# Four-stage graph network on 2708 nodes with attention and layer normalization

A Trainium2 kernel in Tile, and a series of changes to it. Each change is traced through the code, then its result is given.

The kernel keeps 22 row blocks of 128 nodes in SBUF as `x[i]` and their projections as `z[i]`. In `project`, TensorE transposes `x[i]` and multiplies it by a weight; in `aggregate`, 11 groups of 256 adjacency rows are loaded in transposed form and each row block accumulates 22 matmuls in one PSUM tile, which an epilogue on VectorE and ScalarE combines with bias, residual and normalization. During the first `aggregate`, `count` and its closure also fill `rdeg` and `dis` from the loaded adjacency. Between the second and the last aggregation two attention layers compute scores against `wst`, a softmax with its row maximum, an adjacency mask and a weighted sum of `z`, alternating between two score buffers. The framework tracks every tile access, `saved` in DRAM included, and places the semaphores and slots.

## The inputs

The reference program's inputs, by name, type and shape:

~~~text
x: float32 [2708, 512]
adj: float32 [2708, 2708]
L0_gnn_W: float32 [512, 512]
L0_gnn_b: float32 [512]
L1_gnn_W: float32 [512, 512]
L1_gnn_b: float32 [512]
L2_gnn_W_stack: float32 [2, 512, 1024]
L3_gnn_W: float32 [8, 512, 64]
L3_gnn_b: float32 [8, 64]
~~~

## The kernel

This version passes the check below.

~~~python
from contextlib import ExitStack
import concourse.bass as bass
import concourse.tile as tile
from concourse import mybir
from concourse.masks import make_identity
from concourse._compat import with_exitstack
FP = mybir.dt.float32
BF = mybir.dt.bfloat16
AF = mybir.ActivationFunctionType
ALU = mybir.AluOpType
AX = mybir.AxisListType
PSUM = bass.MemoryType.PSUM
DRAM = bass.MemoryType.DRAM
P = 128
N = 2708
D = 512
NB = 22
NP = NB * P
DC = D // P
GW = 256
NG = NP // GW
CH = 452
CHUNKS = [(c, min(CH, N - c)) for c in range(0, N, CH)]
LN_EPS = 1e-5
DEG_EPS = 1e-8
SLOPE = 0.01
@with_exitstack
def kernel_body(
    ctx: ExitStack,
    tc: tile.TileContext,
    x_in: bass.AP,
    adj: bass.AP,
    adj_t: bass.AP,
    w0: bass.AP,
    b0: bass.AP,
    w1: bass.AP,
    b1: bass.AP,
    w2: bass.AP,
    w3: bass.AP,
    b3: bass.AP,
    out: bass.AP,
):
    nc = tc.nc
    const = ctx.enter_context(tc.tile_pool(name="const", bufs=1))
    wpool = ctx.enter_context(tc.tile_pool(name="wpool", bufs=1))
    rows = ctx.enter_context(tc.tile_pool(name="rows", bufs=4))
    turned = ctx.enter_context(tc.tile_pool(name="turned", bufs=3))
    small = ctx.enter_context(tc.tile_pool(name="small", bufs=4))
    ps_mm = ctx.enter_context(tc.tile_pool(name="ps_mm", bufs=3, space=PSUM))
    ps_tr = ctx.enter_context(tc.tile_pool(name="ps_tr", bufs=3, space=PSUM))
    ps_acc = ctx.enter_context(tc.tile_pool(name="ps_acc", bufs=2, space=PSUM))
    scratch = ctx.enter_context(tc.tile_pool(name="scratch", bufs=1, space=DRAM))
    ident = const.tile([P, P], FP, tag="ident", name="ident")
    make_identity(nc, ident)
    ones = const.tile([P, 1], FP, tag="ones", name="ones")
    nc.gpsimd.memset(ones, 1.0)
    ones_b = const.tile([P, 1], BF, tag="ones_b", name="ones_b")
    nc.gpsimd.memset(ones_b, 1.0)
    rdeg = const.tile([P, NB], FP, tag="rdeg", name="rdeg")
    dis = const.tile([P, NB], FP, tag="dis", name="dis")
    x = [const.tile([P, D], FP, tag=f"x{i}", name=f"x{i}") for i in range(NB)]
    z = [const.tile([P, D], FP, tag=f"z{i}", name=f"z{i}") for i in range(NB)]
    saved = scratch.tile([NP, D], FP, tag="saved", name="saved")
    for i in range(NB):
        nc.gpsimd.dma_start(x[i], x_in[bass.ts(i, P), :])
    def load_w(src, width, name):
        w = wpool.tile([P, DC, width], FP, tag="w", name=name)
        nc.gpsimd.dma_start(w, src.rearrange("(c p) f -> p c f", p=P))
        return w
    def rsqrt(dst, src, eps):
        v = small.tile([P, 1], FP, tag="rs_v", name="rs_v")
        y = small.tile([P, 1], FP, tag="rs_y", name="rs_y")
        t = small.tile([P, 1], FP, tag="rs_t", name="rs_t")
        nc.vector.tensor_scalar_add(v, src, eps)
        nc.scalar.activation(y, v, AF.Ln)
        nc.scalar.activation(y, y, AF.Exp, scale=-0.5)
        nc.vector.scalar_tensor_tensor(t, y, y, v, ALU.mult, ALU.mult)
        nc.vector.tensor_scalar(t, t, -0.5, 1.5, ALU.mult, ALU.add)
        nc.vector.tensor_mul(dst, y, t)
    def layernorm(dst, r):
        st = small.tile([P, 6], FP, tag="ln_st", name="ln_st")
        mv = small.tile([P, 2], FP, tag="ln_mv", name="ln_mv")
        rstd = small.tile([P, 1], FP, tag="ln_r", name="ln_r")
        nc.vector.bn_stats(st, r)
        nc.vector.bn_aggr(mv, st)
        rsqrt(rstd, mv[:, 1:2], LN_EPS)
        nc.vector.tensor_scalar(dst, r, mv[:, 0:1], rstd, ALU.subtract, ALU.mult)
    def transposed(src, name):
        ps = ps_tr.tile([P, DC, P], FP, tag="tr", name=f"tr_{name}")
        for c in range(DC):
            nc.tensor.transpose(ps[:, c, :], src[:, bass.ts(c, P)], ident)
        return ps
    def times_w(src, w, lo, name):
        ps = ps_mm.tile([P, D], FP, tag="mm", name=f"mm_{name}")
        for c in range(DC):
            nc.tensor.matmul(
                ps, src[:, c, :], w[:, c, lo : lo + D], start=(c == 0), stop=(c == DC - 1)
            )
        return ps
    def turn(i):
        ps = transposed(x[i], f"x{i}")
        xt = turned.tile([P, DC, P], FP, tag="t", name=f"xt{i}")
        nc.scalar.copy(xt, ps)
        return xt
    def project(w, scale):
        for i in range(NB):
            xt = turn(i)
            ps = times_w(xt, w, 0, f"z{i}")
            if scale is None:
                nc.scalar.copy(z[i], ps)
            else:
                nc.scalar.activation(z[i], ps, AF.Copy, scale=scale[:, i : i + 1])
    def count(g, at, ap):
        some = ap.tile([P, NB, GW], BF, tag="some", name=f"some{g}")
        part = ap.tile([P, GW], FP, tag="part", name=f"part{g}")
        nc.vector.tensor_scalar(some, at, 0.0, None, ALU.not_equal)
        nc.vector.tensor_reduce(part, at.rearrange("p c j -> p j c"), AX.X, ALU.add)
        def rest():
            for j in range(GW // P):
                i = g * (GW // P) + j
                ps = ps_mm.tile([P, 2], FP, tag="mm", name=f"deg{i}")
                for c in range(NB):
                    nc.tensor.matmul(
                        ps[:, 0:1],
                        some[:, c, bass.ts(j, P)],
                        ones_b,
                        start=(c == 0),
                        stop=(c == NB - 1),
                    )
                nc.tensor.matmul(ps[:, 1:2], part[:, bass.ts(j, P)], ones, start=True, stop=True)
                deg = small.tile([P, 2], FP, tag="deg", name=f"deg_sb{i}")
                nc.vector.tensor_copy(deg, ps)
                nc.vector.tensor_scalar_max(deg[:, 0:1], deg[:, 0:1], 1.0)
                nc.vector.reciprocal(rdeg[:, i : i + 1], deg[:, 0:1])
                rsqrt(dis[:, i : i + 1], deg[:, 1:2], DEG_EPS)
        return rest
    def aggregate(epilogue, bias, layer):
        with tc.tile_pool(name=f"adjt{layer}", bufs=2) as ap:
            bt = ap.tile([P, D], FP, tag="bias", name=f"bias{layer}", bufs=1)
            nc.gpsimd.dma_start(bt, bias.partition_broadcast(P))
            for g in range(NG):
                at = ap.tile([P, NB, GW], FP, tag="at", name=f"at{layer}_{g}")
                half = NB // 2
                nc.sync.dma_start(at[:, :half, :], adj_t[g, :, :half, :])
                nc.sync.dma_start(at[:, half:, :], adj_t[g, :, half:, :])
                degrees = count(g, at, ap) if layer == 0 else None
                for j in range(GW // P):
                    i = g * (GW // P) + j
                    acc = ps_acc.tile([P, D], FP, tag="acc", name=f"acc{layer}_{i}")
                    for c in range(NB):
                        nc.tensor.matmul(
                            acc,
                            at[:, c, bass.ts(j, P)],
                            z[c],
                            start=(c == 0),
                            stop=(c == NB - 1),
                        )
                    if degrees and j == 0:
                        degrees()
                    epilogue(i, acc, bt)
    def end0(i, acc, bt):
        r = rows.tile([P, D], FP, tag="row", name=f"r0_{i}")
        nc.vector.tensor_add(r, acc, z[i])
        nc.vector.scalar_tensor_tensor(r, r, rdeg[:, i : i + 1], z[i], ALU.mult, ALU.add)
        nc.vector.tensor_add(r, r, bt)
        nc.vector.scalar_tensor_tensor(r, r, 0.0, x[i], ALU.max, ALU.add)
        layernorm(x[i], r)
    project(load_w(w0, D, "w_0"), None)
    aggregate(end0, b0, 0)
    def end1(i, acc, bt):
        r = rows.tile([P, D], FP, tag="row", name=f"r1_{i}")
        nc.vector.scalar_tensor_tensor(r, acc, dis[:, i : i + 1], bt, ALU.mult, ALU.add)
        nc.vector.tensor_add(r, r, x[i])
        layernorm(x[i], r)
        nc.gpsimd.dma_start(saved[bass.ts(i, P), :], x[i])
    project(load_w(w1, D, "w_1"), dis)
    aggregate(end1, b1, 1)
    with tc.tile_pool(name="gat", bufs=1) as gat, tc.tile_pool(
        name="adjp", bufs=6
    ) as adjp, tc.tile_pool(name="etp", bufs=3) as etp:
        wst = gat.tile([P, DC, N], FP, tag="wst", name="wst")
        smat = [gat.tile([P, NP], FP, tag=f"s{k}", name=f"s{k}") for k in range(2)]
        for s in smat:
            nc.gpsimd.memset(s[:, N:], 0.0)
        def scores(i):
            s = smat[i % 2]
            mx = small.tile([P, len(CHUNKS)], FP, tag="mx", name=f"mx{i}")
            ps = transposed(z[i], f"wh{i}")
            wht = turned.tile([P, DC, P], FP, tag="t", name=f"wht{i}")
            nc.vector.tensor_copy(wht, ps)
            for k, (c0, cw) in enumerate(CHUNKS):
                sp = ps_mm.tile([P, D], FP, tag="mm", name=f"sp{i}_{k}")
                for c in range(DC):
                    nc.tensor.matmul(
                        sp[:, :cw],
                        wht[:, c, :],
                        wst[:, c, c0 : c0 + cw],
                        start=(c == 0),
                        stop=(c == DC - 1),
                    )
                nc.vector.tensor_scalar(
                    s[:, c0 : c0 + cw],
                    sp[:, :cw],
                    1.0,
                    None,
                    ALU.mult,
                    ALU.max,
                    accum_out=mx[:, k : k + 1],
                )
            return mx
        def softmax(i, mx):
            s = smat[i % 2]
            nmax = small.tile([P, 1], FP, tag="nmax", name=f"nmax{i}")
            den = small.tile([P, 1], FP, tag="den", name=f"den{i}")
            rden = small.tile([P, 1], FP, tag="rden", name=f"rden{i}")
            nc.vector.tensor_reduce(nmax, mx, AX.X, ALU.max, negate=True)
            nc.scalar.activation(s[:, :N], s[:, :N], AF.Exp, bias=nmax, accum_out=den)
            nc.vector.reciprocal(rden, den)
            for c0, cw in CHUNKS:
                a = adjp.tile([P, CH], FP, tag="a", name=f"gat_a{i}_{c0}")
                nc.sync.dma_start(a[:, :cw], adj[bass.ts(i, P), c0 : c0 + cw])
                nc.vector.tensor_mul(s[:, c0 : c0 + cw], s[:, c0 : c0 + cw], a[:, :cw])
            return rden
        def weigh(i):
            s = smat[i % 2]
            acc = ps_acc.tile([P, D], FP, tag="acc", name=f"acc2_{i}")
            groups = [list(range(c, min(c + 4, NB))) for c in range(0, NB, 4)]
            def turn_group(k):
                ps = ps_tr.tile([P, 4, P], FP, tag="tr", name=f"etr{i}_{k}")
                et = etp.tile([P, 4, P], FP, tag="et", name=f"et{i}_{k}")
                n = len(groups[k])
                for q, c in enumerate(groups[k]):
                    nc.tensor.transpose(ps[:, q, :], s[:, bass.ts(c, P)], ident)
                if k % 2:
                    nc.vector.tensor_copy(et[:, :n, :], ps[:, :n, :])
                else:
                    nc.scalar.copy(et[:, :n, :], ps[:, :n, :])
                return et
            et = turn_group(0)
            for k, group in enumerate(groups):
                ahead = turn_group(k + 1) if k + 1 < len(groups) else None
                for q, c in enumerate(group):
                    nc.tensor.matmul(
                        acc, et[:, q, :], z[c], start=(c == 0), stop=(c == NB - 1)
                    )
                et = ahead
            return acc
        def end2(i, acc, rden, last):
            r = rows.tile([P, D], FP, tag="row", name=f"r2_{i}")
            nc.vector.scalar_tensor_tensor(r, acc, rden, x[i], ALU.mult, ALU.add)
            if not last:
                nc.vector.scalar_tensor_tensor(x[i], r, SLOPE, r, ALU.mult, ALU.max)
                return
            before = rows.tile([P, D], FP, tag="before", name=f"xb{i}", bufs=2)
            nc.gpsimd.dma_start(before, saved[bass.ts(i, P), :])
            nc.vector.scalar_tensor_tensor(r, r, SLOPE, r, ALU.mult, ALU.max)
            nc.vector.tensor_add(r, r, before)
            layernorm(x[i], r)
        for layer in range(2):
            w = load_w(w2[layer], 2 * D, f"w_2{layer}")
            for i in range(NB):
                xt = turn(i)
                ws = rows.tile([P, D], FP, tag="row", name=f"ws{i}")
                nc.vector.tensor_copy(ws, times_w(xt, w, D, f"ws{i}"))
                nc.scalar.copy(z[i], times_w(xt, w, 0, f"wh{i}"))
                n = min(P, N - i * P)
                ps = transposed(ws, f"ws{i}")
                nc.vector.tensor_copy(wst[:, :, i * P : i * P + n], ps[:, :, :n])
            mx = scores(0)
            rden = softmax(0, mx)
            for i in range(NB):
                if i + 1 < NB:
                    mx = scores(i + 1)
                acc = weigh(i)
                end2(i, acc, rden, layer == 1)
                if i + 1 < NB:
                    rden = softmax(i + 1, mx)
    def end3(i, acc, bt):
        r = rows.tile([P, D], FP, tag="row", name=f"r3_{i}")
        nc.vector.tensor_add(r, acc, bt)
        nc.vector.tensor_add(r, r, x[i])
        o = rows.tile([P, D], FP, tag="row", name=f"o{i}")
        layernorm(o, r)
        n = min(P, N - i * P)
        nc.gpsimd.dma_start(out[i * P : i * P + n, :], o[:n, :])
    project(load_w(w3, D, "w_3"), None)
    aggregate(end3, b3, 3)
def kernel(
    x, adj, L0_gnn_W, L0_gnn_b, L1_gnn_W, L1_gnn_b, L2_gnn_W_stack, L3_gnn_W, L3_gnn_b
):
    import numpy as np
    import concourse.bacc as bacc
    from concourse.bass_utils import run_bass_kernel_spmd
    x, adj = np.asarray(x), np.asarray(adj)
    both = np.pad(adj, ((0, NP - N), (0, NP - N)))
    given = {
        "x": np.pad(x, ((0, NP - N), (0, 0))),
        "adj": np.pad(adj, ((0, NP - N), (0, 0))),
        "adj_t": both.reshape(NG, GW, NB, P).transpose(0, 3, 2, 1),
        "w0": L0_gnn_W,
        "b0": L0_gnn_b,
        "w1": np.asarray(L1_gnn_W).T,
        "b1": L1_gnn_b,
        "w2": L2_gnn_W_stack,
        "w3": np.asarray(L3_gnn_W).transpose(1, 0, 2).reshape(D, D),
        "b3": np.asarray(L3_gnn_b).reshape(D),
    }
    nc = bacc.Bacc("TRN2", target_bir_lowering=False, num_devices=1)
    arrays, args = {}, []
    for name, a in given.items():
        a = np.ascontiguousarray(a)
        arrays[f"in_{name}"] = a
        args.append(
            nc.dram_tensor(
                f"in_{name}", a.shape, mybir.dt.from_np(a.dtype), kind="ExternalInput"
            ).ap()
        )
    args.append(nc.dram_tensor("out", (N, D), FP, kind="ExternalOutput").ap())
    with tile.TileContext(nc) as tc:
        kernel_body(tc, *args)
    r = run_bass_kernel_spmd(nc, [arrays], core_ids=[0])
    return r.results[0]["out"]
~~~

## The check

Each version is built for the chip and then run in the instruction-level simulator with its race detector on. The run must end, and the outputs must be finite and agree with the reference within bounds. A version can fail by a data race (a PSUM bank conflict among them), a semaphore race, a deadlock, NaN or inf, wrong values, a read of memory that it has not written, or a refusal by the build. The simulator fills memory that was never written with NaN and refuses most reads of bytes that still belong to an earlier tile. Tile gives a tile its slot at its first write; tiles of one tag take their slots in the order in which the code first writes them, while other ready work may be reordered; a deadlock over slots is found when the kernel is built.

## Change 1, to the kernel above

~~~diff
--- before.py
+++ after.py
@@ -254,8 +254,7 @@
             before = rows.tile([P, D], FP, tag="before", name=f"xb{i}", bufs=2)
             nc.gpsimd.dma_start(before, saved[bass.ts(i, P), :])
             nc.vector.scalar_tensor_tensor(r, r, SLOPE, r, ALU.mult, ALU.max)
-            nc.vector.tensor_add(r, r, before)
-            layernorm(x[i], r)
+            nc.vector.tensor_add(x[i], r, before)
         for layer in range(2):
             w = load_w(w2[layer], 2 * D, f"w_2{layer}")
             for i in range(NB):
~~~

The change removes the `layernorm` call from the last-layer branch of `end2` and has `tensor_add` write the sum of `r` and `before` straight into `x[i]`. Two things are to be checked: whether `before` holds the rows that `end1` stored in `saved` when the sum is taken, and whether `x[i]` is the layer-normalized row when `turn` and `end3` read it in the last stage.

`end1` stores each block with `nc.gpsimd.dma_start(saved[bass.ts(i, P), :], x[i])`, 22 stores of 128 rows, and `end2` loads the same slice into `before`. `saved` and `before` are both tracked tiles, so the load waits for the store and the `tensor_add` waits for the load. The attention layers' writes to `x[i]` likewise wait until the store has read it. `before` holds the right rows.

`x[i]` now receives the plain sum of `r` and `before`. The remaining `layernorm` calls stand in `end0` and `end1`, which precede attention, and in `end3`, which writes `o`. So `turn` and `end3` read a raw sum where the kernel above gives them rows of mean 0 and variance 1.

`before` has mean 0, but `r` has its negative values shrunk by `SLOPE`, which moves the sum's mean off zero. Through `w3` that mean becomes a multiple of the column sums of `w3`, which differ by column and add up over the neighbours. The `layernorm` in `end3` removes one mean per row and leaves this in the output.

Verdict: it gives wrong values.

Result: the version gave wrong values.

~~~text
output 0 (2708, 512): relative error 7.369e-01 (under 2e-2 is asked for); farthest at (2648, 358): 0.042369384318590164 for -3.513352632522583
~~~

## Change 2, to the kernel above

~~~diff
--- before.py
+++ after.py
@@ -72,8 +72,8 @@
         y = small.tile([P, 1], FP, tag="rs_y", name="rs_y")
         t = small.tile([P, 1], FP, tag="rs_t", name="rs_t")
         nc.vector.tensor_scalar_add(v, src, eps)
-        nc.scalar.activation(y, v, AF.Ln)
-        nc.scalar.activation(y, y, AF.Exp, scale=-0.5)
+        nc.scalar.activation(t, v, AF.Sqrt)
+        nc.vector.reciprocal(y, t)
         nc.vector.scalar_tensor_tensor(t, y, y, v, ALU.mult, ALU.mult)
         nc.vector.tensor_scalar(t, t, -0.5, 1.5, ALU.mult, ALU.add)
         nc.vector.tensor_mul(dst, y, t)
@@ -102,8 +102,10 @@
         xt = turned.tile([P, DC, P], FP, tag="t", name=f"xt{i}")
         nc.scalar.copy(xt, ps)
         return xt
-    def project(w, scale):
+    def project(w, scale, normed=True):
         for i in range(NB):
+            if not normed:
+                layernorm(x[i], x[i])
             xt = turn(i)
             ps = times_w(xt, w, 0, f"z{i}")
             if scale is None:
@@ -254,8 +256,7 @@
             before = rows.tile([P, D], FP, tag="before", name=f"xb{i}", bufs=2)
             nc.gpsimd.dma_start(before, saved[bass.ts(i, P), :])
             nc.vector.scalar_tensor_tensor(r, r, SLOPE, r, ALU.mult, ALU.max)
-            nc.vector.tensor_add(r, r, before)
-            layernorm(x[i], r)
+            nc.vector.tensor_add(x[i], r, before)
         for layer in range(2):
             w = load_w(w2[layer], 2 * D, f"w_2{layer}")
             for i in range(NB):
@@ -283,7 +284,7 @@
         layernorm(o, r)
         n = min(P, N - i * P)
         nc.gpsimd.dma_start(out[i * P : i * P + n, :], o[:n, :])
-    project(load_w(w3, D, "w_3"), None)
+    project(load_w(w3, D, "w_3"), None, normed=False)
     aggregate(end3, b3, 3)
 def kernel(
     x, adj, L0_gnn_W, L0_gnn_b, L1_gnn_W, L1_gnn_b, L2_gnn_W_stack, L3_gnn_W, L3_gnn_b
~~~

The change computes the seed in `rsqrt` with `Sqrt` and `reciprocal`, and moves the layer normalization after the second attention layer from `end2` into `project` behind `normed=False`. Two things are to be checked: whether the in-place `layernorm(x[i], x[i])` precedes every read of `x[i]` by `turn` and `end3`, and whether `t` keeps the square root until `reciprocal` has read it.

`end2` writes `x[i]` with `nc.vector.tensor_add(x[i], r, before)`, and the rest of that layer reads `z`, `wst`, `smat` and other blocks of `x`, not this one; its own `turn(i)` calls all stand earlier. The call with `w3` passes `normed=False`, so each of the 22 trips traces `layernorm(x[i], x[i])` ahead of `turn(i)`. The tracked accesses make `bn_stats` wait for the sum and the transposes wait for the final `tensor_scalar`, which reads and writes each element in the same place. `end3` is traced after all 22 trips. The calls with `w0` and `w1` keep `normed=True`, so every block is normalized once.

`t` takes the root from `AF.Sqrt`, and `nc.vector.reciprocal(y, t)` reads it. The next write to `t` is the `scalar_tensor_tensor`, which needs `y` and so waits for `reciprocal` to finish. The Trainium skill, "ScalarE: Activation LUTs", gives the root a budget of 65536 ULP, about 0.8%. The refinement turns a relative error e into about 1.5e², or 1e-4, and the eps terms keep `v` above zero for an empty row.

Verdict: it passes the check.

Result: the version passed the check.

## Change 3, on top of change 2

~~~diff
--- before.py
+++ after.py
@@ -284,7 +284,7 @@
         layernorm(o, r)
         n = min(P, N - i * P)
         nc.gpsimd.dma_start(out[i * P : i * P + n, :], o[:n, :])
-    project(load_w(w3, D, "w_3"), None, normed=False)
+    project(load_w(w3, D, "w_3"), None)
     aggregate(end3, b3, 3)
 def kernel(
     x, adj, L0_gnn_W, L0_gnn_b, L1_gnn_W, L1_gnn_b, L2_gnn_W_stack, L3_gnn_W, L3_gnn_b
~~~

The change drops the argument `normed=False` from the `project` call with `w3`, so that call takes the default `normed=True`. Two things are to be checked: whether `x[i]` has been layer-normalized between the `tensor_add` in `end2` and its read by `turn`, and whether the `x[i]` that `end3` adds as the residual is the row the reference adds.

`end2` in the second attention layer ends with `nc.vector.tensor_add(x[i], r, before)`, a plain sum. In the version it starts from, the only normalization of that sum is `layernorm(x[i], x[i])` inside `project`, under `if not normed:`. The call is now `project(load_w(w3, D, "w_3"), None)`, so `normed` is `True`, the condition is false on all 22 trips, and each trip goes straight to `turn(i)`. The transposes therefore read raw sums: `before` is normalized, but `r` has its negative side shrunk by `SLOPE`, so a row has neither mean 0 nor variance 1.

`end3` adds the same tile with `nc.vector.tensor_add(r, r, x[i])`, so the residual is raw as well, where the kernel above adds a normalized row. The last `layernorm(o, r)` sees only the finished row. Each neighbour's own scale has by then entered the sum, and each neighbour's mean, multiplied by the column sums of `w3`, differs from column to column. One mean and one variance per row cannot take that out, so the output is wrong.

Verdict: it gives wrong values.

Result: the version gave wrong values.

~~~text
output 0 (2708, 512): relative error 7.369e-01 (under 2e-2 is asked for); farthest at (2648, 358): 0.0423693023622036 for -3.513352632522583
~~~

## Change 4, to the kernel above

~~~diff
--- before.py
+++ after.py
@@ -52,11 +52,8 @@
     scratch = ctx.enter_context(tc.tile_pool(name="scratch", bufs=1, space=DRAM))
     ident = const.tile([P, P], FP, tag="ident", name="ident")
     make_identity(nc, ident)
-    ones = const.tile([P, 1], FP, tag="ones", name="ones")
-    nc.gpsimd.memset(ones, 1.0)
-    ones_b = const.tile([P, 1], BF, tag="ones_b", name="ones_b")
-    nc.gpsimd.memset(ones_b, 1.0)
-    rdeg = const.tile([P, NB], FP, tag="rdeg", name="rdeg")
+    dinv = const.tile([P, NB], FP, tag="dinv", name="dinv")
+    deg1 = const.tile([P, NB], FP, tag="deg1", name="deg1")
     dis = const.tile([P, NB], FP, tag="dis", name="dis")
     x = [const.tile([P, D], FP, tag=f"x{i}", name=f"x{i}") for i in range(NB)]
     z = [const.tile([P, D], FP, tag=f"z{i}", name=f"z{i}") for i in range(NB)]
@@ -102,6 +99,26 @@
         xt = turned.tile([P, DC, P], FP, tag="t", name=f"xt{i}")
         nc.scalar.copy(xt, ps)
         return xt
+    with tc.tile_pool(name="degp", bufs=3) as degp:
+        w = load_w(w0, D, "w_0")
+        for i in range(NB):
+            a = degp.tile([P, N], FP, tag="a", name=f"deg_a{i}")
+            nc.sync.dma_start(a, adj[bass.ts(i, P), :])
+            ones = degp.tile([P, N], BF, tag="ones", name=f"deg_o{i}", bufs=2)
+            same = degp.tile([P, N], BF, tag="same", name=f"deg_s{i}", bufs=2)
+            cnt = small.tile([P, 1], FP, tag="cnt", name=f"cnt{i}")
+            tot = small.tile([P, 1], FP, tag="tot", name=f"tot{i}")
+            nc.vector.tensor_scalar(
+                ones, a, 0.0, None, ALU.not_equal, ALU.add, accum_out=cnt
+            )
+            nc.scalar.activation(same, a, AF.Identity, accum_out=tot)
+            nc.vector.tensor_scalar_max(cnt, cnt, 1.0)
+            nc.vector.tensor_scalar_add(deg1[:, i : i + 1], cnt, 1.0)
+            rsqrt(dinv[:, i : i + 1], cnt, 0.0)
+            rsqrt(dis[:, i : i + 1], tot, DEG_EPS)
+            xt = turn(i)
+            ps = times_w(xt, w, 0, f"z0_{i}")
+            nc.scalar.activation(z[i], ps, AF.Copy, scale=dinv[:, i : i + 1])
     def project(w, scale):
         for i in range(NB):
             xt = turn(i)
@@ -110,30 +127,6 @@
                 nc.scalar.copy(z[i], ps)
             else:
                 nc.scalar.activation(z[i], ps, AF.Copy, scale=scale[:, i : i + 1])
-    def count(g, at, ap):
-        some = ap.tile([P, NB, GW], BF, tag="some", name=f"some{g}")
-        part = ap.tile([P, GW], FP, tag="part", name=f"part{g}")
-        nc.vector.tensor_scalar(some, at, 0.0, None, ALU.not_equal)
-        nc.vector.tensor_reduce(part, at.rearrange("p c j -> p j c"), AX.X, ALU.add)
-        def rest():
-            for j in range(GW // P):
-                i = g * (GW // P) + j
-                ps = ps_mm.tile([P, 2], FP, tag="mm", name=f"deg{i}")
-                for c in range(NB):
-                    nc.tensor.matmul(
-                        ps[:, 0:1],
-                        some[:, c, bass.ts(j, P)],
-                        ones_b,
-                        start=(c == 0),
-                        stop=(c == NB - 1),
-                    )
-                nc.tensor.matmul(ps[:, 1:2], part[:, bass.ts(j, P)], ones, start=True, stop=True)
-                deg = small.tile([P, 2], FP, tag="deg", name=f"deg_sb{i}")
-                nc.vector.tensor_copy(deg, ps)
-                nc.vector.tensor_scalar_max(deg[:, 0:1], deg[:, 0:1], 1.0)
-                nc.vector.reciprocal(rdeg[:, i : i + 1], deg[:, 0:1])
-                rsqrt(dis[:, i : i + 1], deg[:, 1:2], DEG_EPS)
-        return rest
     def aggregate(epilogue, bias, layer):
         with tc.tile_pool(name=f"adjt{layer}", bufs=2) as ap:
             bt = ap.tile([P, D], FP, tag="bias", name=f"bias{layer}", bufs=1)
@@ -143,7 +136,6 @@
                 half = NB // 2
                 nc.sync.dma_start(at[:, :half, :], adj_t[g, :, :half, :])
                 nc.sync.dma_start(at[:, half:, :], adj_t[g, :, half:, :])
-                degrees = count(g, at, ap) if layer == 0 else None
                 for j in range(GW // P):
                     i = g * (GW // P) + j
                     acc = ps_acc.tile([P, D], FP, tag="acc", name=f"acc{layer}_{i}")
@@ -155,17 +147,13 @@
                             start=(c == 0),
                             stop=(c == NB - 1),
                         )
-                    if degrees and j == 0:
-                        degrees()
                     epilogue(i, acc, bt)
     def end0(i, acc, bt):
         r = rows.tile([P, D], FP, tag="row", name=f"r0_{i}")
-        nc.vector.tensor_add(r, acc, z[i])
-        nc.vector.scalar_tensor_tensor(r, r, rdeg[:, i : i + 1], z[i], ALU.mult, ALU.add)
-        nc.vector.tensor_add(r, r, bt)
+        nc.vector.scalar_tensor_tensor(r, z[i], deg1[:, i : i + 1], acc, ALU.mult, ALU.add)
+        nc.vector.scalar_tensor_tensor(r, r, dinv[:, i : i + 1], bt, ALU.mult, ALU.add)
         nc.vector.scalar_tensor_tensor(r, r, 0.0, x[i], ALU.max, ALU.add)
         layernorm(x[i], r)
-    project(load_w(w0, D, "w_0"), None)
     aggregate(end0, b0, 0)
     def end1(i, acc, bt):
         r = rows.tile([P, D], FP, tag="row", name=f"r1_{i}")
~~~

The change replaces `count` with a pass over rows of `adj` that fills `dinv`, `deg1`, `dis` and a scaled `z[i]`, and rewrites `end0` to use them. Two things are to be checked: whether `dinv` applied in both `z[i]` and `end0` gives each neighbour's term the weight the reference gives it, and whether `cnt` and `tot` equal each row's nonzero count and sum.

`z[i]` is stored with `scale=dinv[:, i : i + 1]`, where `dinv` is d to the power -1/2 for a row's count d. `acc` for row i is therefore the sum over j of A_ij z_j / sqrt(d_j), and `end0` multiplies it by `dinv` of row i. The neighbour's weight is A_ij / sqrt(d_i d_j). The kernel above multiplies an unscaled `acc` by `rdeg`, which gives A_ij / d_i. With A_ij = 1, d_i = 4 and d_j = 16 these are 0.125 and 0.25. The row's own term does agree: (d + 1) / d equals 1 + 1/d.

`cnt` accumulates `not_equal` with `ALU.add` over the 2708 columns of one row of `adj`, and `tot` sums the same row through `AF.Identity`. Both match the row's count and sum that the matmuls with `ones_b` and `ones` gave, so `dis` keeps its value and the second place holds.

The first does not. The error factor sqrt(d_i / d_j) changes from neighbour to neighbour inside one sum, so the following `layernorm` cannot undo it, and wrong rows pass into every later stage.

Verdict: it gives wrong values.

Result: the version gave wrong values.

~~~text
output 0 (2708, 512): relative error 3.251e-02 (under 2e-2 is asked for); farthest at (2449, 25): -1.3451387882232666 for -1.6583069562911987
~~~
